# A change to a kernel

A Trainium2 kernel in raw Bass. Each change is traced through the code before it is run; then its result is given, and at the end why.

## The inputs

From the reference program:

~~~python
kernel_name = 'mk_decoder_preln_d1_seqx_r4_3ad1a2'
~~~

The reference program's inputs, by name, type and shape:

~~~text
x: float32 [4, 1024, 256]
ctx_1024: float32 [4, 77, 256]
mask_BxSxS2_ik1: int32 [4, 1024, 77]
L0_attn_Wq: float32 [256, 256]
L0_attn_bq: float32 [256]
L0_attn_Wk: float32 [256, 64]
L0_attn_bk: float32 [64]
L0_attn_Wv: float32 [256, 64]
L0_attn_bv: float32 [64]
L0_attn_Wo: float32 [256, 256]
L0_attn_bo: float32 [256]
L0_xattn_Wq: float32 [16, 256, 64]
L0_xattn_Wk: float32 [16, 256, 64]
L0_xattn_Wv: float32 [16, 256, 64]
L0_xattn_Wo: float32 [1024, 256]
L0_ffn_ln_scale: float32 [256]
L0_ffn_ln_bias: float32 [256]
L0_ffn_gate_w: float32 [8, 256]
L0_ffn_Wg: float32 [8, 256, 512]
L0_ffn_Wu: float32 [8, 256, 512]
L0_ffn_Wd: float32 [8, 512, 256]
L0_ffn_sWg: float32 [256, 512]
L0_ffn_sWu: float32 [256, 512]
L0_ffn_sWd: float32 [512, 256]
~~~

## The kernel

This version passes the check below. Parts that the changes do not touch are left out, as marked.

~~~python
import concourse.bass as bass
from concourse import mybir
from contextlib import ExitStack
F32 = mybir.dt.float32
F32R = mybir.dt.float32r
BF16 = mybir.dt.bfloat16
I32 = mybir.dt.int32
U32 = mybir.dt.uint32
ALU = mybir.AluOpType
ACT = mybir.ActivationFunctionType
AX = mybir.AxisListType
P = 128
D = 256
KD = D // P
B = 4
S = 1024
TB = S // P
NT = B * TB
# ... lines 19 to 21 left out
NH = 16
NKV = 4
GH = NH // NKV
HD = D // NH
NG = B * NKV
SCALE = HD ** -0.5
NE = 8
TOP = 2
NTM = (TOP * B * S + NE * (P - 1)) // P
# ... lines 31 to 39 stand in the diff
LEAD = 10
NU = GH * TB
def at(i, per, plus):
    return i * per + plus
def peeled(i, below):
    return isinstance(i, int) and i < below
def staggered(eng, n, lags, step):
# ... lines 47 to 49 left out
        step(lambda lag, s=s: (s - lag, (s - lag) % 2) if 0 <= s - lag < n else None)
    if low < n:
        with eng.Fori(low // 2, n // 2) as j:
            for e in range(2):
# ... lines 54 to 69 stand in the diff
        def sb(name, shape, dt=F32):
            return ctx.enter_context(nc.sbuf_tensor(name, shape, dt))
        def sem(name):
            return ctx.enter_context(nc.semaphore(name))
        wq = sb("wq_sb", [P, KD, D])
        wk = sb("wk_sb", [P, KD, NKV * HD])
        wv = sb("wv_sb", [P, KD, NKV * HD])
        bqk = sb("bqk_sb", [P, 3])
        bv = sb("bv_sb", [P, NKV * HD])
        stats = sb("stats", [P, 2, QUAD, 6])
        mean_var = sb("mean_var", [P, 2, QUAD, 2])
        var_eps = sb("var_eps", [P, 2, QUAD])
        neg_half = sb("neg_half", [P, QUAD])
# ... lines 83 to 90 stand in the diff
        NQ = NT // QUAD
        XLOADS = 4
        x_loaded = [sem(f"x_loaded{n}") for n in range(XLOADS)]
        w_loaded = sem("w_loaded")
        consts = sem("consts")
        stats_done = sem("stats_done")
        mv_done = sem("mv_done")
        veps_done = sem("veps_done")
        rstd_done = sem("rstd_done")
        xn_done = sem("xn_done")
# ... lines 101 to 110 stand in the diff
        MS = [(0, P), (1, P), (2, NKV * HD)]
        NM = len(MS)
        NSTORE = 16 * NM
        block = ctx.enter_context(nc.Block())
        @block.sync
        def _(sp):
            x = T["x"].rearrange("b (t p) d -> p (b t) d", p=P)
            for n in range(XLOADS):
                tiles = slice(n * QUAD, (n + 1) * QUAD if n < XLOADS - 1 else NT)
                sp.dma_start(X[:, tiles, :], x[:, tiles, :]).then_inc(x_loaded[n], 16)
                if n < 2:
                    sp.wait_ge(x_loaded[n], 16)
            def step(quad):
                if t := quad(2):
                    i, e = t
                    b = i // (S // HALF)
# ... lines 127 to 140 stand in the diff
        @block.gpsimd
        def _(pool):
            pool.memset(neg_half[:, :], -0.5).then_inc(consts, 1)
            pool.memset(ident[:, :], 0.0).then_inc(consts, 1)
            pool.wait_ge(consts, 2)
            pool.affine_select(out=ident[:, :], in_=ident[:, :], compare_op=ALU.not_equal, fill=1.0,
                               base=0, pattern=[[-1, P]], channel_multiplier=1).then_inc(consts, 1)
            pool.memset(VA[:, :, :, :], 0.0).then_inc(consts, 1)
            pool.wait_ge(consts, 4)
            pool.memset(VA[:, :, :, HD:HD + 1], 1.0).then_inc(consts, 1)
            pool.wait_ge(consts, 5)
            def step(quad):
                if t := quad(0):
                    i, e = t
# ... lines 155 to 167 stand in the diff
            def step(quad):
                if t := quad(1):
                    i, e = t
# ... lines 171 to 173 left out
                    for q in range(QUAD):
                        dve.tensor_scalar(xn[:, e, q, :], X[:, i * QUAD + q, :], mean_var[:, e, q, 0:1], rstd[:, e, q:q + 1],
                                          ALU.subtract, ALU.mult).then_inc(xn_done, 1)
                if t := quad(0):
                    i, e = t
                    if isinstance(i, int) and i < XLOADS:
                        dve.wait_ge(x_loaded[i], 16)
                    for q in range(QUAD):
                        dve.bn_stats(stats[:, e, q, :], X[:, i * QUAD + q, :]).then_inc(stats_done, 1)
                if t := quad(2):
                    i, e = t
                    if isinstance(i, int) and i == 0:
# ... lines 186 to 196 stand in the diff
                        dve.wait_ge(xn_done, at(i, QUAD, -QUAD))
                        dve.sem_inc(T["waited_dve"], 1)
                    dve.wait_ge(stats_done, at(i, QUAD, QUAD))
                    dve.sem_inc(T["waited_dve"], 1)
# ... lines 201 to 203 left out
                    dve.tensor_scalar(var_eps[:, e, :], mean_var[:, e, :, 1], LN_EPS, None, ALU.add).then_inc(veps_done, 1)
                if t := quad(2):
                    i, e = t
                    dve.wait_ge(v_done, at(i, 1, 1))
                    for g in range(NKV):
                        dve.tensor_tensor(VA[:, i // (S // HALF) + g * B, bass.ds(i % (S // HALF) * QUAD, QUAD), 0:HD],
                                          psV[:, e, 0:QUAD * NKV * HD].rearrange("p (t g d) -> p g t d", t=QUAD, g=NKV)[:, g, :, :],
                                          bv[:, g * HD:(g + 1) * HD].rearrange("p (a d) -> p a d", a=1).to_broadcast([P, QUAD, HD]),
                                          ALU.add).then_inc(va_done, 1)
            staggered(dve, NQ, range(3), step)
        @block.scalar
        def _(act):
# ... lines 216 to 218 left out
            act.dma_start(bqk[:, :], T["bqk"]).then_inc(w_loaded, 16)
            act.dma_start(bv[:, :], T["bv"].rearrange("(a n) -> a n", a=1).to_broadcast([P, NKV * HD])).then_inc(w_loaded, 16)
            act.wait_ge(w_loaded, 16 * 5)
            def step(quad):
                def turned(q):
                    if t := quad(1):
# ... lines 225 to 228 left out
                        act.activation(xnT[:, e, :, q * P:(q + 1) * P],
                                       psT[:, q % 2, 0:KD * P].rearrange("p (k n) -> p k n", k=KD), ACT.Copy).then_inc(xnT_done, 1)
                def part1(m, rows):
                    if t := quad(2):
                        i, e = t
                        act.wait_ge(proj_done, at(i, NM, m + 1))
# ... lines 235 to 241 stand in the diff
                turned(2)
# ... lines 243 to 253 stand in the diff
            def step(quad):
                def turn(q):
                    if t := quad(1):
# ... lines 257 to 263 left out
                def project(m, rows):
                    if t := quad(2):
                        i, e = t
# ... lines 267 to 273 stand in the diff
                        mm.then_inc(proj_done, 1)
                project(*MS[0])
                turn(0)
                turn(1)
                project(*MS[1])
                turn(2)
                turn(3)
                project(*MS[2])
                if t := quad(2):
                    i, e = t
                    if not peeled(i, 2):
                        pe.wait_ge(va_done, at(i, NKV, -NKV))
                    for q in range(QUAD):
                        for k in range(KD):
                            mm = pe.matmul(psV[:, e, q * NKV * HD:(q + 1) * NKV * HD], xnT[:, e, k, q * P:(q + 1) * P], wv[:, k, :],
# ... lines 289 to 291 left out
            pe.wait_ge(consts, 5)
            staggered(pe, NQ, range(3), step)
def phase_attention(nc, T):
    VA, OU, QS, KS, m_parts = T["VA"], T["OU"], T["QS"], T["KS"], T["m_parts"]
    xs, loaded = T["xs"], T["loaded"]
    with ExitStack() as ctx:
        def sb(name, shape, dt=F32):
            return ctx.enter_context(nc.sbuf_tensor(name, shape, dt))
        def sem(name):
            return ctx.enter_context(nc.semaphore(name))
        VG = sb("VG", [P, 2, TB, VW])
# ... lines 303 to 325 stand in the diff
        b_done = sem("b_done")
# ... lines 327 to 367 stand in the diff
                    pool.wait_ge(pv_done, count(i, TB, -TB))
                    pool.sem_inc(T["waited_pool"], 1)
                pool.tensor_copy(VG[:, e, :, :], VA[:, i, :, :]).then_inc(v_copied, 1)
            def maxima(i):
                pool.wait_ge(v_copied, count(i, 1, 1))
                pool.wait_ge(neg_done, count(i, 1, 1))
                if not (isinstance(i, int) and i < 1):
                    pool.wait_ge(mt_done, count(i, 1, 0))
# ... lines 376 to 388 stand in the diff
            with pool.Fori(1, NG // 2) as j:
                for e in range(2):
                    values(j * 2 + e, e)
                    maxima(j * 2 + e)
            pool.wait_ge(xs_cleared, 16)
# ... lines 394 to 415 stand in the diff
            with dve.Fori(1, NG // 2) as j:
                for e in range(2):
                    maxima(j * 2 + e)
            turn_parts(NG - 1)
        @block.scalar
        def _(act):
            def take_out(i):
                act.wait_ge(pv_done, count(i, TB, TB))
                act.activation(OU[:, :, :].rearrange("p g (b n) -> p (g b) n", b=B)[:, i, :], psO[:, :, :].rearrange("p a n -> p (a n)"), ACT.Copy).then_inc(out_copied, 1)
            def exps(i):
                for c in range(TB):
                    for h in range(GH):
                        u = c * GH + h
                        act.wait_ge(b_done, count(i, NU, u + 1))
                        if c >= 2 or not (isinstance(i, int) and i < 1):
                            if h == 0:
                                act.wait_ge(pv_done, count(i, TB, c - 1))
                        act.activation(PT[:, c % 2, h, :], psB[:, u % 2, :, :].rearrange("p a n -> p (a n)"), ACT.Exp,
                                       scale=SCALE).then_inc(exp_done, 1)
                    if c == 0 and not (isinstance(i, int) and i < 1):
                        take_out(count(i, 1, -1))
            exps(0)
            exps(1)
            with act.Fori(1, NG // 2) as j:
                for e in range(2):
                    exps(j * 2 + e)
# ... lines 442 to 461 stand in the diff
                    pe.wait_ge(exp_done, count(i, NU, (c + 1) * GH))
                if c == 0 and q == 0:
                    pe.wait_ge(v_copied, count(i, 1, 1))
                    if not (isinstance(i, int) and i < 1):
                        pe.wait_ge(out_copied, count(i, 1, 0))
                for h in range(GH):
                    mm = pe.matmul(psO[h * VW:(h + 1) * VW, q // 2, cols], VG[:, e, c, :], PT[:, c % 2, h, q * S // 4:(q + 1) * S // 4],
# ... lines 469 to 486 stand in the diff
                    elif not (isinstance(i, int) and i < 1):
                        times_values(i - 1, 1 - e, c + TB, q)
# ... lines 489 to 507 stand in the diff
XD = 64
SC = 77
XW = XH * XD
# ... lines 511 to 516 left out
def phase_self_out(nc, T):
    X, OU, ident = T["X"], T["OU"], T["ident"]
    with ExitStack() as ctx:
        def sb(name, shape, dt=F32):
            return ctx.enter_context(nc.sbuf_tensor(name, shape, dt))
        def sem(name):
            return ctx.enter_context(nc.semaphore(name))
        wo = sb("wo_sb", [P, KD, D])
        bo = sb("bo_sb", [P, D])
        OT = sb("OT", [P, 2, NKV, P])
# ... lines 527 to 529 left out
        psR = ctx.enter_context(nc.psum_tensor("psR", [P, 2, HALF], F32))
        psU = ctx.enter_context(nc.psum_tensor("psU", [P, 2, HALF], F32))
        psY = ctx.enter_context(nc.psum_tensor("psY", [P, 2, HALF], F32))
# ... lines 533 to 544 left out
        def _(sp):
            sp.dma_start(wo[:, :, :], T["Wo"].rearrange("(k p) n -> p k n", p=P)).then_inc(w_in, 16)
            sp.dma_start(bo[:, :], T["bo"].rearrange("(a n) -> a n", a=1).to_broadcast([P, D])).then_inc(w_in, 16)
            def load(i, e):
                if not peeled(i, 2):
                    sp.wait_ge(rows_done, at(i, 1, -1))
                sp.dma_start(OT[:, e, :, :], OU[:, :, bass.ds(i * P, P)]).then_inc(sums_in[e], 16)
# ... lines 552 to 559 left out
        def _(pool):
            pool.wait_ge(w_in, 32)
            with pool.Fori(0, NT) as i:
                pool.tensor_tensor(X[:, i, :], X[:, i, :], bo[:, :], ALU.add).then_inc(bias_added, 1)
# ... lines 564 to 594 left out
        def _(dve):
            def step(tile):
                if t := tile(0):
# ... lines 598 to 603 left out
                    dve.reciprocal(recip[:, e, :], rows[:, :, HD]).then_inc(recip_done, 1)
# ... lines 605 to 608 left out
                if t := tile(2):
# ... lines 610 to 612 left out
                    dve.tensor_tensor(X[:, i, :], psY[:, e, 0:D], X[:, i, :], ALU.add).then_inc(x_added, 1)
            staggered(dve, NT, (0, 1, 2), step)
        @block.scalar
        def _(act):
            def copy(i, e):
# ... lines 618 to 620 left out
                act.activation(ONT[:, e, :, :], psU[:, e, 0:D].rearrange("p (k n) -> p k n", k=KD), ACT.Copy).then_inc(turned_in, 1)
# ... lines 622 to 626 left out
def phase_context(nc, T):
    ident, MX, VO, mx_kept, mx_in = T["ident"], T["MX"], T["VO"], T["mx_kept"], T["mx_in"]
    ORDER = [2, 3, 0, 1]
    with ExitStack() as ctx:
        def sb(name, shape, dt=F32):
            return ctx.enter_context(nc.sbuf_tensor(name, shape, dt))
        def sem(name):
            return ctx.enter_context(nc.semaphore(name))
# ... lines 635 to 673 left out
        def _(sp):
# ... lines 675 to 683 left out
            for b in range(2):
                semaphore, value = read_out(NPROD * b + NMX - 1)
                sp.wait_ge(semaphore, value)
                for part in range(2):
                    sp.dma_start(mx_kept[ORDER[b], part, :, :, :], MX[part][:, b, :, :].bitcast(F32)).then_inc(mx_in, 16)
# ... lines 689 to 745 left out
        def _(dve):
# ... lines 747 to 755 left out
            def take_in(b):
                for v in range(NPROD):
                    if v < NMX:
                        high, low, source = scores_unit(b, v)
                        dve.wait_ge(high_in, NMX * b + v + 1)
                        dve.tensor_tensor(low, source, high, ALU.subtract).then_inc(prod_in[1], 1)
                    elif by_dve(v):
                        to, source = values_unit(b, v)
                        dve.wait_ge(prod_done, NPROD * b + v + 1)
                        dve.tensor_copy(to, source).then_inc(prod_in[1], 1)
# ... lines 766 to 771 left out
        def _(act):
            def prepare(b):
# ... lines 774 to 776 left out
                act.activation(cxT[:, :, :], psT[:, 0, 0:KD * SC].rearrange("p (k n) -> p k n", n=SC), ACT.Copy).then_inc(turned_in, 1)
                for q in range(2):
# ... lines 779 to 781 left out
                    for half in range(2):
                        rows = slice(half * XD, (half + 1) * XD)
                        act.activation(KX[rows, b % 2, 4 * q:4 * q + 4, half * SC:(half + 1) * SC],
                                       psK[rows, q, 0:4 * SC].rearrange("p (r n) -> p r n", n=SC), ACT.Copy).then_inc(k_in, 1)
            def take_in(b):
                for v in range(NPROD):
                    if v == 0 and b >= 2:
                        act.wait_ge(mx_in, 32 * (b - 1))
                    if v < NMX:
                        high, _, source = scores_unit(b, v)
                        act.wait_ge(prod_done, NPROD * b + v + 1)
                        act.activation(high, source, ACT.Copy).then_inc(high_in, 1)
                    elif not by_dve(v):
                        to, source = values_unit(b, v)
                        act.wait_ge(prod_done, NPROD * b + v + 1)
                        act.activation(to, source, ACT.Copy).then_inc(prod_in[0], 1)
# ... lines 798 to 803 left out
def phase_cross(nc, T):
    X, XF, LG, ident, MX, VO = T["X"], T["XF"], T["LG"], T["ident"], T["MX"], T["VO"]
    mx_kept, mx_in = T["mx_kept"], T["mx_in"]
    with ExitStack() as ctx:
        def sb(name, shape, dt=F32):
            return ctx.enter_context(nc.sbuf_tensor(name, shape, dt))
        def sem(name):
            return ctx.enter_context(nc.semaphore(name))
# ... lines 812 to 822 left out
        neg_max = sb("x_neg_max", [P, 2, XH])
# ... lines 824 to 855 left out
        veps_done = sem("x_veps_done")
        rstd_done = sem("x_rstd_done")
# ... lines 858 to 874 left out
        def _(sp):
# ... lines 876 to 878 left out
            def load(i, e):
                if not peeled(i, 2):
                    sp.wait_ge(s_in, at(i, 3, -3))
                sp.dma_start(mask[:, e, :], mk[i, :, :]).then_inc(mask_in[e], 16)
# ... lines 883 to 910 left out
                        pool.sem_inc(T["waited_pool"], 1)
# ... lines 912 to 1147 left out
    def sem(name):
        return stack.enter_context(nc.semaphore(f"tile_{name}"))
    return ([sem("x_even"), sem("x_odd")],) + tuple(sem(name) for name in (
        "t_done", "t_in", "g_done", "u_done", "silu_done", "h_done", "ht_done", "ht_in", "y_done", "y_in"))
def shared_half(nc, T, first, base, rows_of, pool_beside, sync_beside, dve_beside=None, sync_first=None, dve_before=None):
    X, ident = T["X"], T["ident"]
# ... lines 1154 to 1156 left out
    with ExitStack() as ctx:
        def sb(name, shape, dt=F32):
            return ctx.enter_context(nc.sbuf_tensor(f"{tag}_{name}", shape, dt))
        def psum(name, banks):
            return ctx.enter_context(nc.psum_tensor(f"{tag}_{name}", [P, banks, HALF], F32))
        def sem(name):
            return ctx.enter_context(nc.semaphore(f"{tag}_{name}"))
# ... lines 1164 to 1172 left out
        def _(sp):
            def load(i, e):
                if not peeled(i, 2):
                    sp.wait_ge(t_done, at(i, 1, base - 1))
                sp.dma_start(xt[:, e, :], rows_of(i + first)).then_inc(x_in[e], 16)
# ... lines 1178 to 1266 left out
        def _(act):
            def step(tile):
# ... lines 1269 to 1280 left out
                if t := tile(0):
# ... lines 1282 to 1285 left out
                    act.activation(xfT[0][:, e, :, :], psT[:, 0, 0:D].rearrange("p (k n) -> p k n", n=P), ACT.Copy).then_inc(t_high, 1)
            staggered(act, N, range(3), step)
def phase_scatter(nc, T):
    X, XF, POS, xs, x_kept, kept = T["X"], T["XF"], T["POS"], T["xs"], T["x_kept"], T["kept"]
    added = T["tile_sems"][-1]
    with nc.semaphore("scattered") as scattered:
# ... lines 1292 to 1306 left out
        def keep(sp, j):
# ... lines 1308 to 1310 left out
            sp.dma_start(x_kept[:, bass.ds(j * 2, 2), :], X[:, bass.ds(j * 2, 2), :]).then_inc(kept, 16)
# ... lines 1312 to 1314 left out
def phase_route(nc, T):
    LG, W12, POS, tile_expert = T["LG"], T["W12"], T["POS"], T["tile_expert"]
    with ExitStack() as ctx:
        def sb(name, shape, dt=F32):
            return ctx.enter_context(nc.sbuf_tensor(name, shape, dt))
        def sem(name):
            return ctx.enter_context(nc.semaphore(name))
        A3 = [P, NT, NE]
        top = sb("r_top", [P, NT])
# ... lines 1324 to 1331 left out
        both = sb("r_both", A3)
        den = sb("r_den", [P, NT])
        before = sb("r_before", [P, P])
# ... lines 1335 to 1340 left out
        slot = sb("r_slot", A3)
# ... lines 1342 to 1360 left out
        def _(sp):
# ... lines 1362 to 1365 left out
            sp.dma_start(T["x_kept"][:, NT // 2:NT, :], T["X"][:, NT // 2:NT, :]).then_inc(T["kept"], 16)
        @block.gpsimd
        def _(pool):
# ... lines 1369 to 1378 left out
            for n, w in enumerate(("WG", "WU", "WD")):
                high, low = T["shared_split"][n]
                pool.wait_ge(shared_high, n + 1)
                pool.tensor_tensor(low[:, :, :], T[w][:, 0, :, :], high[:, :, :], ALU.subtract).then_inc(T["shared_low"], 1)
        @block.scalar
        def _(act):
            act.wait_ge(shared_in, 16 * 3)
            for n, w in enumerate(("WG", "WU", "WD")):
                act.activation(T["shared_split"][n][0][:, :, :], T[w][:, 0, :, :], ACT.Copy).then_inc(shared_high, 1)
# ... lines 1388 to 1397 left out
        def _(dve):
# ... lines 1399 to 1405 left out
            dve.tensor_tensor(ex[:, :, :], LG[:, :, :], over_e(top[:, :]), ALU.subtract).then_inc(max_off, 1)
# ... lines 1407 to 1418 left out
            dve.tensor_tensor(both[:, :, :], chosen[:, 0, :, :], chosen[:, 1, :, :], ALU.add).then_inc(chosen_done, 1)
# ... lines 1420 to 1454 left out
def phase_experts(nc, T):
    base = NT // 2
    ident, WG, WU, WD, tile_expert, xs, ys = (T[k] for k in ("ident", "WG", "WU", "WD", "tile_expert", "xs", "ys"))
    with ExitStack() as ctx:
        def sb(name, shape, dt=F32):
            return ctx.enter_context(nc.sbuf_tensor(name, shape, dt))
        def sem(name):
            return ctx.enter_context(nc.semaphore(name))
# ... lines 1463 to 1485 left out
        def _(sp):
            def load(i, e):
                if not peeled(i, 2):
                    sp.wait_ge(t_done, at(i, 1, base - 1))
                sp.dma_start(xt[:, e, :], xs_t[i, :, :]).then_inc(x_in[e], 16)
# ... lines 1491 to 1498 left out
        def _(pool):
# ... lines 1500 to 1502 left out
            for m in range(2 * BY_POOL):
# ... lines 1504 to 1506 left out
                pool.tensor_tensor(low[:, x, :, :], w[:, x, :, :], high[:, x, :, :], ALU.subtract).then_inc(w_low_pool, 1)
# ... lines 1508 to 1558 left out
        def _(dve):
            for x in range(BY_POOL, NE):
                for n, (w, high, low) in enumerate(SPLIT):
                    dve.wait_ge(w_high, 2 * x + n + 1)
                    dve.tensor_tensor(low[:, x, :, :], w[:, x, :, :], high[:, x, :, :], ALU.subtract).then_inc(w_low, 1)
            def step(tile):
                if t := tile(0):
                    i, e = t
                    dve.wait_ge(t_high, at(i, 1, 1))
                    dve.tensor_tensor(xT[1][:, e, :, :], psT[:, 0, 0:D].rearrange("p (k n) -> p k n", n=P), xT[0][:, e, :, :],
                                      ALU.subtract).then_inc(t_in, 1)
# ... lines 1570 to 1582 left out
        def _(act):
            act.wait_ge(T["experts_in"], 16 * 3 * NE)
            for x in range(NE):
                for w, high, low in SPLIT:
                    act.activation(high[:, x, :, :], w[:, x, :, :], ACT.Copy).then_inc(w_high, 1)
            def step(tile):
                if t := tile(2):
# ... lines 1590 to 1593 left out
                    act.activation(HT[:, e, :, :], psH[:, 0, :].rearrange("p (k n) -> p k n", n=P), ACT.Copy).then_inc(ht_in, 1)
# ... lines 1595 to 1600 left out
                if t := tile(0):
# ... lines 1602 to 1605 left out
                    act.activation(xT[0][:, e, :, :], psT[:, 0, 0:D].rearrange("p (k n) -> p k n", n=P), ACT.Copy).then_inc(t_high, 1)
            staggered(act, NTM, range(3), step)
def phase_combine(nc, T):
    X, W12, POS, ys, out = T["X"], T["W12"], T["POS"], T["ys"], T["out"]
    with ExitStack() as ctx:
        def sem(name):
            return ctx.enter_context(nc.semaphore(name))
        NB = 4
        rows = ctx.enter_context(nc.sbuf_tensor("c_rows", [P, TOP, NB, D], F32))
# ... lines 1615 to 1617 left out
        stored = sem("c_stored")
        out_t = out.rearrange("b (t p) d -> p (b t) d", p=P)
        def gather(pool):
            for t in range(NT):
                if t >= NB:
                    pool.wait_ge(added, t - NB + 1)
                for c in range(TOP):
                    pool.indirect_dma_start(out=rows[:, c, t % NB, :], out_offset=None, in_=ys,
                                            in_offset=bass.IndirectOffsetOnAxis(ap=POS[:, c, t:t + 1], axis=0),
                                            ).then_inc(gathered[t % NB], 16)
        def add(dve, i, e):
            for d in range(2):
# ... lines 1630 to 1632 left out
                dve.scalar_tensor_tensor(X[:, t, :], rows[:, 0, n, :], W12[:, 0, bass.ds(t, 1)], X[:, t, :],
                                         ALU.mult, ALU.add).then_inc(first, 1)
                dve.wait_ge(first, at(i, 2, d + 1))
                dve.scalar_tensor_tensor(X[:, t, :], rows[:, 1, n, :], W12[:, 1, bass.ds(t, 1)], X[:, t, :],
                                         ALU.mult, ALU.add).then_inc(added, 1)
        first_in, rest_in = sem("c_first_in"), sem("c_rest_in")
        def load_back(sp):
            for start in (NT // 2, 0):
                sp.dma_start(X[:, start:start + NB, :], T["x_kept"][:, start:start + NB, :]).then_inc(first_in, 16)
            for start in (NT // 2, 0):
                sp.dma_start(X[:, start + NB:start + NT // 2, :], T["x_kept"][:, start + NB:start + NT // 2, :]).then_inc(rest_in, 16)
        def stream_in(dve, i):
            if isinstance(i, int) and i < 2:
                dve.wait_ge((first_in, rest_in)[i], 32)
        def store(sp, j):
            sp.wait_ge(added, at(j, 4, 4))
            sp.dma_start(out_t[:, bass.ds(j * 4, 4), :], X[:, bass.ds(j * 4, 4), :]).then_inc(stored, 16)
            if isinstance(j, int) and j == NT // 4 - 1:
                sp.wait_ge(stored, 16 * (NT // 4))
        shared_half(nc, T, NT // 2, NT // 2 + NTM, lambda i: T["xf_kept"][:, bass.ds(i - NT // 2, 1), :], gather, store, add, load_back,
                    stream_in)
def decoder_layer(nc, T):
    with ExitStack() as ctx:
        def dram(name, shape, dt):
            return nc.dram_tensor(name, shape, dt, kind="Internal").ap()
        T["place"] = {}
# ... lines 1659 to 1667 stand in the diff
        T["xf_kept"] = dram("xf_kept", [P, NT // 2, D], F32)
        T["mx_kept"] = dram("mx_kept", [B, 2, P, KD, XH * SC], F32)
        T["mx_in"] = ctx.enter_context(nc.semaphore("mx_in"))
        T["kept"] = ctx.enter_context(nc.semaphore("kept"))
        T["waited_dve"] = ctx.enter_context(nc.semaphore("waited_dve"))
        T["waited_pool"] = ctx.enter_context(nc.semaphore("waited_pool"))
        sb(ctx, "X", [P, NT, D])
        sb(ctx, "ident", [P, P])
        with ExitStack() as attention:
# ... lines 1677 to 1684 stand in the diff
            phase_self_out(nc, T)
        sb(ctx, "XF", [P, NT, D])
        sb(ctx, "LG", [P, NT, NE])
        with ExitStack() as cross:
            T["MX"] = [cross.enter_context(nc.sbuf_tensor(f"MX_{part}", [P, 2, KD, XH * SC], F32R)) for part in ("high", "low")]
            sb(cross, "VO", [P, B, NPK, D])
            phase_context(nc, T)
            phase_cross(nc, T)
        T["shared_split"] = [[ctx.enter_context(nc.sbuf_tensor(f"{name}_{part}", shape, F32R)) for part in ("high", "low")]
# ... lines 1694 to 1708 left out
def kernel(**inputs):
# ... lines 1710 to 1712 left out
    def rows(name):
        return np.ascontiguousarray(inputs[name])
# ... lines 1715 to 1721 left out
    wo = np.asarray(inputs["L0_attn_Wo"]).reshape(GH, NKV, HD, D).transpose(1, 0, 2, 3)
    wqx = np.asarray(inputs["L0_xattn_Wq"])
    arrays = {
        "x": rows("x"), "ctx": rows("ctx_1024"), "mask": rows("mask_BxSxS2_ik1"),
        "Wq": rows("L0_attn_Wq"), "Wk": rows("L0_attn_Wk"), "Wv": rows("L0_attn_Wv"),
        "bqk": columns(inputs["L0_attn_bq"], inputs["L0_attn_bk"]), "bv": rows("L0_attn_bv"),
# ... lines 1728 to 1737 left out
    T = {name: nc.dram_tensor(f"in_{name}", a.shape, mybir.dt.from_np(a.dtype), kind="ExternalInput").ap()
         for name, a in arrays.items()}
# ... lines 1740 to 1743 left out
~~~

## The check

Each version is built for the chip and then run in the instruction-level simulator with its race detector on. The run must end, and the outputs must be finite and agree with the reference within bounds. A version can fail by a data race, a semaphore race, a deadlock, NaN or inf, wrong values, a read of memory that it has not written, or a refusal by the build. The simulator fills memory that was never written with NaN and refuses most reads of bytes that still belong to an earlier tile.

## Change 1, to the kernel above

~~~diff
--- before.py
+++ after.py
@@ -31,9 +31,9 @@
 NTM += NTM % 2
 NSLOT = NTM * P
 VW = 32
-Q_PARTS = (3, 2, 1)
-KQ = sum(Q_PARTS) * HD
-KM = KQ + 3
+ROWS = P // 2
+KQ = 3 * HD
+KM = KQ + 2
 HALF = 512
 SLOTS = 4
 TURN_AT = 4
@@ -54,16 +54,18 @@
                 step(lambda lag, j=j, e=e: (j * 2 + (e - lag), (e - lag) % 2))
     for s in range(n, n + depth - 1):
         step(lambda lag, s=s: (s - lag, (s - lag) % 2) if 0 <= s - lag < n else None)
-def load_group(eng, T, i, e):
-    g, b = i // B, i % B
-    row = 0
-    for kp, nq in enumerate(Q_PARTS):
-        eng.dma_start(T["KS"][row:row + nq * HD, i % SLOTS, :],
-                      T["k_parts"][b, kp:kp + 1, g, :, :].to_broadcast([nq, HD, S])).then_inc(T["loaded"][e], 16)
-        for a in range(nq):
-            eng.dma_start(T["QS"][row:row + HD, i % SLOTS, :, :],
-                          T["q_parts"][b, a, g, :, :, :].rearrange("h d n -> d h n")).then_inc(T["loaded"][e], 16)
-            row += HD
+def load_group(eng, T, i, slot):
+    g, b, e = i // B, i % B, slot % 2
+    KS, QS = T["KS"].bitcast(F32), T["QS"].bitcast(F32)
+    for r in range(2):
+        top = r * ROWS
+        eng.dma_start(KS[top:top + 2 * HD, slot, :],
+                      T["k_parts"][b, 0:1, g, :, :].to_broadcast([2, HD, S])).then_inc(T["loaded"][e], 16)
+        eng.dma_start(KS[top + 2 * HD:top + KQ, slot, :], T["k_parts"][b, 1, g, :, :]).then_inc(T["loaded"][e], 16)
+        for part, at_row in ((0, 0), (1, HD), (0, 2 * HD)):
+            eng.dma_start(QS[top + at_row:top + at_row + HD, slot, :, :],
+                          T["q_parts"][b, part, g, :, :, :].rearrange("(a r) d n -> r d a n", r=2)[r]).then_inc(T["loaded"][e], 16)
+NLOAD = 16 * 2 * 5
 def phase_qkv(nc, T):
     X, ident, VA, q_parts, k_parts = T["X"], T["ident"], T["VA"], T["q_parts"], T["k_parts"]
     with ExitStack() as ctx:
@@ -83,8 +85,7 @@
         rstd = sb("rstd", [P, 2, QUAD])
         xn = sb("xn", [P, 2, QUAD, D])
         xnT = sb("xnT", [P, 2, KD, HALF])
-        part = sb("part", [P, 2, 3, 3, HALF], BF16)
-        rest = sb("rest", [P, 2, 3, HALF])
+        part = sb("part", [P, 2, 2, 3, HALF], F32R)
         psT = ctx.enter_context(nc.psum_tensor("psT", [P, 2, HALF], F32))
         psQ = ctx.enter_context(nc.psum_tensor("psQ", [P, 3, HALF], F32))
         psV = ctx.enter_context(nc.psum_tensor("psV", [P, 2, HALF], F32))
@@ -101,10 +102,8 @@
         tr_done = sem("tr_done")
         xnT_done = sem("xnT_done")
         proj_done = sem("proj_done")
-        p1_done = sem("p1_done")
-        rest_done = sem("rest_done")
-        p2_done = sem("p2_done")
-        p3_done = sem("p3_done")
+        high_done = sem("high_done")
+        low_done = sem("low_done")
         v_done = sem("v_done")
         va_done = sem("va_done")
         stored = [sem("stored_even"), sem("stored_odd")]
@@ -127,14 +126,15 @@
                     tokens = bass.ds(i % (S // HALF) * HALF, HALF)
                     if isinstance(i, int) and i >= NQ - 2:
                         sp.wait_ge(stored[e], NSTORE * (NQ // 2 - 2))
+                        sp.wait_ge(consts, 7)
                         load_group(sp, T, i - (NQ - 2), e)
                     for m, rows in MS:
-                        sp.wait_ge(p3_done, at(i, NM, m + 1))
+                        sp.wait_ge(low_done, at(i, NM, m + 1))
                         if m < 2:
                             to = q_parts.rearrange("b j g h d n -> b j (g h d) n")[b, :, m * P:(m + 1) * P, tokens]
                         else:
                             to = k_parts.rearrange("b j g d n -> b j (g d) n")[b, :, :, tokens]
-                        sp.dma_start(to.rearrange("j r n -> r j n"), part[0:rows, e, :, m, :]).then_inc(stored[e], 16)
+                        sp.dma_start(to.rearrange("j r n -> r j n"), part.bitcast(F32)[0:rows, e, :, m, :]).then_inc(stored[e], 16)
             staggered(sp, NQ, range(3), step)
             for e in range(2):
                 sp.wait_ge(stored[e], NSTORE * NQ // 2)
@@ -155,13 +155,10 @@
                     pool.wait_ge(veps_done, at(i, 1, 1))
                     pool.tensor_tensor(rstd[:, e, :], var_eps[:, e, :], neg_half[:, :], ALU.pow).then_inc(rstd_done, 1)
                     pool.wait_ge(rstd_done, at(i, 1, 1))
-                if t := quad(2):
-                    i, e = t
-                    for m, rows in MS:
-                        pool.wait_ge(p2_done, at(i, NM, m + 1))
-                        pool.tensor_tensor(part[0:rows, e, 2, m, :], rest[0:rows, e, m, :],
-                                           part[0:rows, e, 1, m, :], ALU.subtract).then_inc(p3_done, 1)
-                        pool.wait_ge(p3_done, at(i, NM, m + 1))
+                    if isinstance(i, int) and i in (1, 2):
+                        top = (i - 1) * ROWS
+                        pool.memset(T["KS"].bitcast(F32)[top + 2 * HD:top + ROWS, :, :], 1.0).then_inc(consts, 1)
+                        pool.wait_ge(consts, 5 + i)
             staggered(pool, NQ, range(3), step)
         @block.vector
         def _(dve):
@@ -186,11 +183,9 @@
                         dve.wait_ge(w_loaded, 16 * 5)
                         dve.wait_ge(consts, 5)
                     for m, rows in MS:
-                        dve.wait_ge(p1_done, at(i, NM, m + 1))
-                        if not peeled(i, 2):
-                            dve.wait_ge(p3_done, at(i, NM, m + 1 - 2 * NM))
-                        dve.scalar_tensor_tensor(rest[0:rows, e, m, :], psQ[0:rows, m, :], bqk[0:rows, m:m + 1],
-                                                 part[0:rows, e, 0, m, :], ALU.add, ALU.subtract).then_inc(rest_done, 1)
+                        dve.wait_ge(high_done, at(i, NM, m + 1))
+                        dve.scalar_tensor_tensor(part[0:rows, e, 1, m, :], psQ[0:rows, m, :], bqk[0:rows, m:m + 1],
+                                                 part.bitcast(F32)[0:rows, e, 0, m, :], ALU.add, ALU.subtract).then_inc(low_done, 1)
                 if t := quad(0):
                     i, e = t
                     if not peeled(i, 2):
@@ -235,7 +230,7 @@
                         if m == 0 and not peeled(i, 2):
                             act.wait_ge(stored[e], (i - e) // 2 * NSTORE)
                         act.activation(part[0:rows, e, 0, m, :], psQ[0:rows, m, :], ACT.Identity,
-                                       bias=bqk[0:rows, m:m + 1]).then_inc(p1_done, 1)
+                                       bias=bqk[0:rows, m:m + 1]).then_inc(high_done, 1)
                 turned(0)
                 turned(1)
                 part1(*MS[0])
@@ -243,11 +238,6 @@
                 turned(3)
                 part1(*MS[1])
                 part1(*MS[2])
-                if t := quad(2):
-                    i, e = t
-                    for m, rows in MS:
-                        act.wait_ge(rest_done, at(i, NM, m + 1))
-                        act.activation(part[0:rows, e, 1, m, :], rest[0:rows, e, m, :], ACT.Copy).then_inc(p2_done, 1)
             staggered(act, NQ, range(3), step)
         @block.tensor
         def _(pe):
@@ -267,7 +257,7 @@
                         if m == 0:
                             pe.wait_ge(xnT_done, at(i, QUAD, QUAD))
                         if not peeled(i, 1):
-                            pe.wait_ge(rest_done, at(i, NM, m + 1 - NM))
+                            pe.wait_ge(low_done, at(i, NM, m + 1 - NM))
                         for k in range(KD):
                             w = wk[:, k, :] if m == 2 else wq[:, k, m * P:(m + 1) * P]
                             mm = pe.matmul(psQ[0:rows, m, :], w, xnT[:, e, k, :], start=(k == 0), stop=(k == KD - 1))
@@ -303,23 +293,20 @@
         PT = sb("PT", [P, 2, GH, S])
         half_max = sb("half_max", [P, NU, 2])
         neg_max = sb("neg_max", [P, NU])
-        max_rest = sb("max_rest", [P, NU])
-        max_parts = sb("max_parts", [P, 3, NU], BF16)
-        max_parts_t = sb("max_parts_t", [P, 3, NU], BF16)
+        max_parts = sb("max_parts", [P, 2, NU], F32R)
+        max_parts_t = sb("max_parts_t", [P, 2, NU])
         zero = sb("zero_row", [P, 1, D])
         psA = ctx.enter_context(nc.psum_tensor("psA", [P, 2, HALF], F32))
         psB = ctx.enter_context(nc.psum_tensor("psB", [P, 2, 2, HALF], F32))
         psO = ctx.enter_context(nc.psum_tensor("psO", [P, 2, HALF], F32))
-        ones_set = sem("ones_set")
+        zero_set = sem("zero_set")
         xs_cleared = sem("xs_cleared")
         v_copied = sem("v_copied")
         a_done = sem("a_done")
         max_taken = sem("max_taken")
         neg_done = sem("neg_done")
         m1_done = sem("m1_done")
-        mr_done = sem("mr_done")
         m2_done = sem("m2_done")
-        m3_done = sem("m3_done")
         mt_done = sem("mt_done")
         m_stored = sem("m_stored")
         rows_set = [sem("rows_set_even"), sem("rows_set_odd")]
@@ -327,41 +314,44 @@
         exp_done = sem("exp_done")
         pv_done = sem("pv_done")
         out_copied = sem("out_copied")
-        NROWS = 16
-        NLOAD = 16 * (len(Q_PARTS) + sum(Q_PARTS))
+        NROWS = 16 * 2
         block = ctx.enter_context(nc.Block())
         def count(i, per, plus):
             return i * per + plus
+        def half_of(h):
+            return h % 2 * ROWS, h // 2
+        def unit_a(v):
+            return (v + 1 + LEAD) % GH, v // GH
         @block.sync
         def _(sp):
-            def load(i, e):
+            def load(i, slot):
                 if not (isinstance(i, int) and i < SLOTS):
                     sp.wait_ge(pv_done, count(i, TB, -TB * (SLOTS - 1)))
-                load_group(sp, T, i, e)
-            def rows(i, e):
+                load_group(sp, T, i, slot)
+            def rows(i, slot):
                 sp.wait_ge(mt_done, count(i, 1, 1))
-                for part in range(3):
+                for part in range(2):
                     sp.dma_start(m_parts[i, part, :].rearrange("(u k n) -> k u n", k=4, n=32),
                                  max_parts_t[:, part, :]).then_inc(m_stored, 16)
-                sp.wait_ge(m_stored, count(i, 48, 48))
-                sp.dma_start(QS[KQ:KM, i % SLOTS, :, :].rearrange("a h n -> a (h n)"), m_parts[i, :, :]).then_inc(rows_set[e], 16)
+                sp.wait_ge(m_stored, count(i, 32, 32))
+                for r in range(2):
+                    sp.dma_start(QS.bitcast(F32)[r * ROWS + KQ:r * ROWS + KM, slot, :, :],
+                                 m_parts[i, :, :].rearrange("j (a r n) -> r j a n", r=2, n=S)[r]).then_inc(rows_set[slot % 2], 16)
             for i in range(2):
                 rows(i, i)
-                load(i + 2, i)
-            with sp.Fori(1, NG // 2 - 1) as j:
-                for e in range(2):
-                    rows(j * 2 + e, e)
-                    load(j * 2 + (e + 2), e)
+                load(i + 2, i + 2)
+            with sp.Fori(0, NG // SLOTS - 1) as j:
+                for e in range(SLOTS):
+                    rows(j * SLOTS + (e + 2), (e + 2) % SLOTS)
+                    load(j * SLOTS + (e + 4), e)
             for i in range(NG - 2, NG):
-                rows(i, i % 2)
+                rows(i, i % SLOTS)
             for e in range(2):
                 sp.wait_ge(rows_set[e], NROWS * (NG // 2))
         @block.gpsimd
         def _(pool):
-            pool.memset(KS[KQ:P, :, :], 1.0).then_inc(ones_set, 1)
-            pool.wait_ge(ones_set, 1)
-            pool.memset(zero[:, :, :], 0.0).then_inc(ones_set, 1)
-            pool.wait_ge(ones_set, 2)
+            pool.memset(zero[:, :, :], 0.0).then_inc(zero_set, 1)
+            pool.wait_ge(zero_set, 1)
             pool.dma_start(xs.rearrange("(t p) d -> p t d", p=P), zero[:, :, :].to_broadcast([P, NTM, D])).then_inc(xs_cleared, 16)
             def values(i, e):
                 if not (isinstance(i, int) and i < 2):
@@ -376,13 +366,8 @@
                     pool.sem_inc(T["waited_pool"], 1)
                 pool.tensor_copy(max_parts[:, 0, :], neg_max[:, :]).then_inc(m1_done, 1)
                 pool.wait_ge(m1_done, count(i, 1, 1))
-                pool.tensor_tensor(max_rest[:, :], neg_max[:, :], max_parts[:, 0, :], ALU.subtract).then_inc(mr_done, 1)
-                pool.wait_ge(mr_done, count(i, 1, 1))
-                pool.sem_inc(T["waited_pool"], 1)
-                pool.tensor_copy(max_parts[:, 1, :], max_rest[:, :]).then_inc(m2_done, 1)
+                pool.tensor_tensor(max_parts[:, 1, :], neg_max[:, :], max_parts[:, 0, :], ALU.subtract).then_inc(m2_done, 1)
                 pool.wait_ge(m2_done, count(i, 1, 1))
-                pool.tensor_tensor(max_parts[:, 2, :], max_rest[:, :], max_parts[:, 1, :], ALU.subtract).then_inc(m3_done, 1)
-                pool.wait_ge(m3_done, count(i, 1, 1))
             for i in range(2):
                 values(i, i)
                 maxima(i)
@@ -394,22 +379,23 @@
         @block.vector
         def _(dve):
             def turn_parts(i):
-                dve.wait_ge(m3_done, count(i, 1, 1))
+                dve.wait_ge(m2_done, count(i, 1, 1))
                 if not (isinstance(i, int) and i < 1):
-                    dve.wait_ge(m_stored, count(i, 48, 0))
-                dve.transpose(max_parts_t[:, :, :], max_parts[:, :, :]).then_inc(mt_done, 1)
+                    dve.wait_ge(m_stored, count(i, 32, 0))
+                dve.transpose(max_parts_t[:, :, :], max_parts.bitcast(F32)[:, :, :]).then_inc(mt_done, 1)
             def maxima(i):
                 if not (isinstance(i, int) and i < 1):
                     dve.wait_ge(neg_done, count(i, 1, 0))
                 for u in range(NU):
+                    h, t = unit_a(u)
                     for n in range(2):
                         dve.wait_ge(a_done, count(i, 2 * NU, 2 * u + n + 1))
-                        dve.tensor_reduce(half_max[:, u, n:n + 1], psA[:, n, :], axis=AX.X, op=ALU.max).then_inc(max_taken, 1)
+                        dve.tensor_reduce(half_max[:, h * TB + t, n:n + 1], psA[:, n, :], axis=AX.X, op=ALU.max).then_inc(max_taken, 1)
                     if u == TURN_AT and not (isinstance(i, int) and i < 1):
                         turn_parts(count(i, 1, -1))
                 dve.wait_ge(max_taken, count(i, 2 * NU, 2 * NU))
                 if not (isinstance(i, int) and i < 1):
-                    dve.wait_ge(m3_done, count(i, 1, 0))
+                    dve.wait_ge(m2_done, count(i, 1, 0))
                 dve.tensor_reduce(neg_max[:, :], half_max[:, :, :], axis=AX.X, op=ALU.max, negate=True).then_inc(neg_done, 1)
             maxima(0)
             maxima(1)
@@ -442,20 +428,22 @@
             take_out(NG - 1)
         @block.tensor
         def _(pe):
-            def pass_a(i, u, n):
-                h, t = divmod(u, TB)
+            def pass_a(i, slot, u, n):
+                h, t = unit_a(u)
+                top, a = half_of(h)
                 if not (isinstance(i, int) and i == 0 and u == 0):
                     pe.wait_ge(max_taken, count(i, 2 * NU, 2 * u + n - 1))
-                pe.matmul(psA[:, n, :], QS[0:KQ, i % SLOTS, h, t * P:(t + 1) * P], KS[0:KQ, i % SLOTS, n * HALF:(n + 1) * HALF],
+                pe.matmul(psA[:, n, :], QS[top:top + KQ, slot, a, t * P:(t + 1) * P], KS[top:top + KQ, slot, n * HALF:(n + 1) * HALF],
                           start=True, stop=True).then_inc(a_done, 1)
-            def pass_b(i, u):
+            def pass_b(i, slot, u, n):
                 c, h = divmod(u, GH)
-                if not (isinstance(i, int) and i == 0 and u < 2):
+                top, a = half_of(h)
+                if n == 0 and not (isinstance(i, int) and i == 0 and u < 2):
                     pe.wait_ge(exp_done, count(i, NU, u - 1))
-                for n in range(2):
-                    mm = pe.matmul(psB[:, u % 2, n, :], KS[0:KM, i % SLOTS, c * P:(c + 1) * P],
-                                   QS[0:KM, i % SLOTS, h, n * HALF:(n + 1) * HALF], start=True, stop=True)
-                mm.then_inc(b_done, 1)
+                mm = pe.matmul(psB[:, u % 2, n, :], KS[top:top + KM, slot, c * P:(c + 1) * P],
+                               QS[top:top + KM, slot, a, n * HALF:(n + 1) * HALF], start=True, stop=True)
+                if n == 1:
+                    mm.then_inc(b_done, 1)
             def times_values(i, e, c, q):
                 cols = slice(q % 2 * HALF // 2, (q % 2 + 1) * HALF // 2)
                 if q == 0:
@@ -469,18 +457,18 @@
                                    start=(c == 0 and q % 2 == 0), stop=(c == TB - 1 and q % 2 == 1))
                 if q == 3:
                     mm.then_inc(pv_done, 1)
-            def group(i, e):
+            def group(i, slot):
+                e = slot % 2
                 pe.wait_ge(rows_set[e], count(i - e, NROWS // 2, NROWS))
                 for u in range(NU):
                     ahead = 1 if u < NU - LEAD else 2
                     has_a = not isinstance(i, int) or i + ahead < NG
                     if u == NU - LEAD and has_a:
                         pe.wait_ge(loaded[e], count(i - e, NLOAD // 2, 2 * NLOAD))
-                    if has_a:
-                        pass_a(i + ahead, (u + LEAD) % NU, 0)
-                    pass_b(i, u)
-                    if has_a:
-                        pass_a(i + ahead, (u + LEAD) % NU, 1)
+                    for n in range(2):
+                        if has_a:
+                            pass_a(i + ahead, (slot + ahead) % SLOTS, (u + LEAD) % NU, n)
+                        pass_b(i, slot, u, n)
                     c, q = divmod(u - GH - 1, 4)
                     if c >= 0:
                         times_values(i, e, c, q)
@@ -489,19 +477,18 @@
             pe.wait_ge(loaded[0], NLOAD)
             for u in range(NU):
                 for n in range(2):
-                    pass_a(0, u, n)
+                    pass_a(0, 0, u, n)
             pe.wait_ge(loaded[1], NLOAD)
             for u in range(LEAD):
                 for n in range(2):
-                    pass_a(1, u, n)
-            pe.wait_ge(ones_set, 1)
-            group(0, 0)
-            group(1, 1)
-            with pe.Fori(1, NG // 2 - 1) as j:
-                for e in range(2):
-                    group(j * 2 + e, e)
-            group(NG - 2, 0)
-            group(NG - 1, 1)
+                    pass_a(1, 1, u, n)
+            for i in range(SLOTS):
+                group(i, i)
+            with pe.Fori(1, NG // SLOTS - 1) as j:
+                for e in range(SLOTS):
+                    group(j * SLOTS + e, e)
+            for i in range(NG - SLOTS, NG):
+                group(i, i % SLOTS)
             for u in range(NU, NU + GH + 1):
                 times_values(NG - 1, 1, *divmod(u - GH - 1, 4))
 XH = 16
@@ -1659,9 +1646,9 @@
         def sb(stack, name, shape, dt=F32):
             T["place"][name] = -(-nc.sbuf_base // 32) * 32
             T[name] = stack.enter_context(nc.sbuf_tensor(name, shape, dt))
-        T["q_parts"] = dram("q_parts", [B, 3, NKV, GH, HD, S], BF16)
-        T["k_parts"] = dram("k_parts", [B, 3, NKV, HD, S], BF16)
-        T["m_parts"] = dram("m_parts", [NG, 3, GH * S], BF16)
+        T["q_parts"] = dram("q_parts", [B, 2, NKV, GH, HD, S], F32)
+        T["k_parts"] = dram("k_parts", [B, 2, NKV, HD, S], F32)
+        T["m_parts"] = dram("m_parts", [NG, 2, GH * S], F32)
         T["xs"] = dram("xs", [NSLOT, D], F32)
         T["ys"] = dram("ys", [NSLOT, D], F32)
         T["x_kept"] = dram("x_kept", [P, NT, D], F32)
@@ -1677,8 +1664,8 @@
             sb(attention, "VA", [P, NG, TB, VW])
             sb(attention, "OU", [P, NKV, B * S])
             with ExitStack() as stacks:
-                sb(stacks, "QS", [P, SLOTS, GH, S], BF16)
-                sb(stacks, "KS", [P, SLOTS, S], BF16)
+                sb(stacks, "QS", [P, SLOTS, GH // 2, S], F32R)
+                sb(stacks, "KS", [P, SLOTS, S], F32R)
                 T["loaded"] = [stacks.enter_context(nc.semaphore(f"loaded_{e}")) for e in ("even", "odd")]
                 phase_qkv(nc, T)
                 phase_attention(nc, T)
~~~

### Trace

1. Hunks in order.
 - Constants: `ROWS=64`, `KQ=48`, `KM=50`.
 - `load_group`: takes a slot and issues ten DMAs into `KS`/`QS` (F32 view). `NLOAD=16*2*5`.
 - phase_qkv: `part` becomes [P,2,2,3,512] F32R and `rest` goes. `high_done`/`low_done` replace four semaphores. Pool memsets part of `KS` (consts 6, 7), and sync waits for `consts` 7.
 - phase_attention: two-part maxima, `zero_set`, `NROWS=32`, `half_of`, `unit_a`, explicit slots, passes A and B interleaved by n, loops by four.
 - decoder_layer: F32 DRAM parts, `QS` [P,4,2,1024] and `KS` [P,4,1024], both F32R.

2. Product rows. K rows are high, high, low (top+0, +16, +32). Q rows are high, low, high. The sum is QhKh+QlKh+QhKl, and only low times low is dropped. Rows 48 and 49 hold ones in `KS` and the two negated-max parts in `QS`, so `KM=50` fits in 64. Both operands start at partition 0 or 64, a legal row start. Head h goes to `top=h%2*64, a=h//2`. The load's `(a r) d n` with r=2 gives h=2a+r, and `j (a r n)` in `rows` gives the same. The heads agree.

3. Who writes the ones? Pool memsets `KS[top+32:top+64]` at i=1 (top 0) and i=2 (top 64), all four slots. The start of the peeling is partly left out, but `isinstance(i, int) and i < XLOADS` in quad(0) has to work for i=2 and 3 in the passing code, so i=1 and 2 are plain ints and are not reached again as ints. `consts` goes 5, then 6, waited, then 7. K low lands in rows 32..47, which the memset also writes. Sync waits for `consts` 7 before the first `load_group`, so the memset is first. Later loads write rows 0..47 only, so rows 48 and 49 keep 1.0. The removed `pe.wait_ge(ones_set, 1)` is covered through `loaded`, which follows `consts` 7.

4. `part` chain. ACT writes high from `psQ`, increment `high_done`. Vector waits `at(i,3,m+1)`, reads `psQ` bank m and high, writes low, increment `low_done`. PE waits `low_done` at 3(i-1)+m+1 before rewriting bank m; ACT's read precedes Vector's, so both readers are finished. ACT and Vector meet on one bank only in sequence. Can Vector overwrite low while the store of quad i-2 reads it? ACT's m=0 waits `stored[e]` at (i-e)/2*48 and Vector follows `high_done`, so no. The removed Vector wait on `p3_done` protected `rest`, which is gone. Sync waits `low_done` before each store, and low implies high.

5. Removed Pool block. Its waits ordered only part/rest. Does `rstd` keep protection? Vector's `xn_done` wait at 4(i-1) covers the xn of i-2 before `veps_done` for i, and Pool waits on that. Closed.

6. First loads. At i=6, group 0 needs quads 0 and 1 stored. `stored[0]>=96` gives quads 0 and 2. Quad 1 follows from `low_done` of quad 5, behind ACT's `stored[1]>=96`. At i=7 group 1 needs quads 2 and 3: `stored[1]>=96`, and quad 6's chain gives `stored[0]>=144`. Ordered.

7. Maxima indices. `unit_a(v)` = ((v+11)%4, v//4), a bijection on 32 units, used alike by PE and Vector. Vector writes `half_max[:, h*8+t, n]`. After the block transpose, the store address is u*128+partition = h*1024+token. That matches the heads in `rows`. The stored order of completion in `a_done`/`max_taken` stays by v.

8. Max parts. Pool writes high after `neg_done` and `mt_done` i, waits `m1_done`, writes low from `neg_max` and high, then `m2_done`. Vector transposes after `m2_done` and m_stored 32i. It rewrites `neg_max` only after `m2_done` i. The transpose is now on 4-byte words in 32 by 32 blocks; the Trainium skill states no dtype limit for the DVE path. PSUM is not involved.

9. Load counts. Ten DMAs give 160 = `NLOAD`. Group 0 at u=22 waits `loaded[0]>=320`, groups 0 and 2. Can load(4) help to meet this? It needs `pv_done` 8, finished in group 1, after the wait. Group 7: `rows_set[1]` wait is 6*16+32=128, four groups of 32. rows(2) cannot help the wait for 32, since it needs pass A of group 2, issued after that wait. `m_stored` goes in steps of 32 with a full wait.

10. Slots. Sync: loads 2 and 3 to slots 2 and 3. j=0: rows 2..5 in slots 2,3,0,1, loads 4..7 in slots 0..3. j=1: rows 6..9, loads 8..11. j=2: rows 10..13, loads 12..15; then rows 14 and 15 in slots 2 and 3. rows(4) writes slot 0 after load(4) waited for `pv_done` 8, so pass B of group 0 is over. PE: groups 0..3, then j=1,2 gives 4..11, then 12..15. Pass A uses (slot+ahead)%4; group 13 at u=22 takes group 15 in slot 3. Group 14 has ahead 2 giving 16, which is excluded.

11. PE banks. In one step pass A has h=(u+21)%4=(u+1)%4 and pass B has h=u%4, so opposite row halves. The PSUM page of the Trainium skill warns of two row tiles writing one bank at once. Here A writes psA bank n and B writes psB[u%2,n], different banks. Successive A writes to bank n change row tile, but `max_taken` at 2u+n-1 stands between. psB[u%2] is rewritten by u+2, same parity, after `exp_done` u-1. `b_done` on n=1 covers n=0, because matmuls complete in order.

12. Progress. turn_parts(1) runs at unit 4 of maxima(2), fed by pass A(2) in group 0 from u=22, which needs load(2), issued after rows(0). Group 1 then finds rows(1). rows(2) needs the lead of group 3 in group 1, whose load(3) is already issued. load(4), issued after rows(2), itself waits only for PV of group 0. No cycle.

13. Space. Shared in bytes: X 32768, ident 512, VA 16384, OU 65536, QS 32768, KS 16384 = 164352. phase_qkv: weights 2048+512+512, bqk 12, bv 256, small 192+64+32+16+32, xn 8192, xnT 8192, part 24576 = 44636. Total 208988, under 100 more with padding, against about 208 KiB usable. Attention: 164352+36736=201088. Both fit.

14. Operand kinds. ACT, Vector and Pool already write F32R outputs in printed code. Pool's `tensor_copy` into F32R and `bitcast` taken before indexing are the newer forms. DRAM is F32 with F32 views on the SBUF side, so no DMA casts and HWDGE stays legal. The removed `waited_pool` increment has no printed waiter.

15. Weighing. No fault was found. The riskiest new access is the memset of `KS` rows that K low later overwrites, closed by `sp.wait_ge(consts, 7)`. Residual risk lies with the build's view of the F32R bitcasts and the 4-byte transpose. The forecast is a pass.

Verdict before the run: it passes the check (chance of passing: 80 in 100).

### Result

The version passed the check. It also gave the right result on a Trainium2 chip.

## Why change 1 passed

A near version failed with a data race:

~~~text
RaceCondition: Serialization hazard (Pool instruction with Q7 core 0 writing SBUF partitions 32-47 then Pool instruction with Q7 core 2 writing SBUF partitions 32-47): the earlier instruction is Pool instruction #11 and engine Pool is only synchronized with Pool instructions through #10 when the current instruction issues; two Q7 cores both reading, or both writing, the same 16 SBUF partitions at the same time can corrupt data and hang the Pool engine (seen on trn2 hardware). Make the Pool engine wait for the earlier instruction's completion before it issues the current one.
Earlier instruction:
[cut]
~~~

From that version to this one:

~~~diff
--- before.py
+++ after.py
@@ -150,6 +150,4 @@
             pool.memset(VA[:, :, :, HD:HD + 1], 1.0).then_inc(consts, 1)
             pool.wait_ge(consts, 5)
-            for r in range(2):
-                pool.memset(T["KS"].bitcast(F32)[r * ROWS + 2 * HD:(r + 1) * ROWS, :, :], 1.0).then_inc(consts, 1)
             def step(quad):
                 if t := quad(0):
@@ -158,4 +156,8 @@
                     pool.tensor_tensor(rstd[:, e, :], var_eps[:, e, :], neg_half[:, :], ALU.pow).then_inc(rstd_done, 1)
                     pool.wait_ge(rstd_done, at(i, 1, 1))
+                    if isinstance(i, int) and i in (1, 2):
+                        top = (i - 1) * ROWS
+                        pool.memset(T["KS"].bitcast(F32)[top + 2 * HD:top + ROWS, :, :], 1.0).then_inc(consts, 1)
+                        pool.wait_ge(consts, 5 + i)
             staggered(pool, NQ, range(3), step)
         @block.vector
~~~

The easiest place to break it was the Pool memset that starts away from partition 0. `pool.memset(T["KS"].bitcast(F32)[top + 2 * HD:top + ROWS, :, :], 1.0)` starts at partition 32 at i=1, so by the rule that Q7 cores count from the operand's start, core 0 writes partitions 32-47. The next full-height Pool instruction, such as the `ALU.pow` into `rstd`, starts at 0, so core 2 writes those partitions.

The buffers differ, so no data dependency joins them. The hazard is two cores on one group of 16 partitions, as the message states. The GPSIMD page adds that program order does not hold the cores back.

The near version issued both `KS` memsets after `pool.wait_ge(consts, 5)` with no Pool wait for them. The message's core 0, then core 2, both writing 32-47, fits the first memset and likely the first `pow`; the pair is cut.

Here the memset follows `pool.wait_ge(rstd_done, at(i, 1, 1))`, which finishes the preceding `pow`. `pool.wait_ge(consts, 5 + i)` finishes the memset: 6 at i=1, 7 at i=2. The next `pow` comes after that. `sp.wait_ge(consts, 7)` separately puts both memsets before the DMAs that fill rows 32-47 and 96-111.

The trace in hindsight. The forecast was right. Step 3 came nearest to deciding it: it has `consts` go to 6, be waited for, then 7. It used this for data order into the loads and never asked which Q7 core serves partitions 32-47. Step 5 said that the removed Pool block's waits ordered only `part` and `rest`, and checked `rstd` for data order only. Step 15 picked the right memset but named `sp.wait_ge(consts, 7)`, which does not order Pool against itself. Step 11 is loose on `psB`: unit u+2 waits for `exp_done` at u+1, which covers the read of unit u. Recounted and holding: 96 and 144 for `stored`, 320 and 128 in step 9, the slots, 208988 and 201088 bytes. The pass settles step 15's doubts about the F32R bitcasts and the 4-byte transpose, and the chip gave the right result. Steps 3 and 13 leaned slightly on left-out lines for the peeling and padding.

To carry over. When a change adds a Pool instruction whose operand starts at a partition other than 0, check for a Pool wait on completion both before and after it against neighbours with another start partition, even where the buffers are unrelated.
